# A change to a kernel

A Trainium2 kernel in Tile for eight cores. Each change is traced through the code before it is run; then its result is given, and at the end why.

## The reference

~~~python
import numpy as np
import jax
import jax.numpy as jnp
def _softmax(x, axis=-1):
    return jax.nn.softmax(x, axis=axis)
def _gelu(x):
    return jax.nn.gelu(x, approximate=True)
def _silu(x):
    return jax.nn.silu(x)
def _sigmoid(x):
    return jax.nn.sigmoid(x)
def _layernorm(x, axis=-1, eps=1e-05):
    m = jnp.mean(x, axis=axis, keepdims=True)
    v = jnp.var(x, axis=axis, keepdims=True)
    return (x - m) / jnp.sqrt(v + eps)
def _scatter_add(tgt, idx, src, axis=0):
    return tgt.at[idx].add(src)
def _segment_sum(src, seg, n):
    return jax.ops.segment_sum(src, seg, n)
kernel_name = 'mk_macaron_d1_jaxref_r8_b13800'
def setup_float32(seed: int=0):
    np.random.seed(seed)
    _w = jnp.asarray
    def _L0_attn_setup():
        import math
        import jax, jax.numpy as jnp
        import numpy as np
        HEADS = 16
        key = jax.random.key(0)
        k1, k2, k3, k4, k5 = jax.random.split(key, 5)
        B, S, D = (2, 256, 128)
        return {'x': jax.random.normal(k1, (B, S, D), dtype=jnp.float32), 'Wqkv': jax.random.normal(k2, (3 * D, D), dtype=jnp.float32) * (1.0 / math.sqrt(D)), 'bqkv': jax.random.normal(k3, (3 * D,), dtype=jnp.float32) * 0.02, 'Wo': jax.random.normal(k4, (D, D), dtype=jnp.float32) * (1.0 / math.sqrt(D)), 'bo': jax.random.normal(k5, (D,), dtype=jnp.float32) * 0.02}
    _L0_attn_in = _L0_attn_setup()
    def _L0_ffn_setup():
        import jax, jax.numpy as jnp
        import numpy as np
        D_MODEL = 128
        D_MLP = 512
        N_EXPERTS = 8
        TOP_K = 2
        BATCH = 1
        POS = 256
        key = jax.random.key(0)
        k0, k1, k2, k3, k4 = jax.random.split(key, 5)
        s = 0.02
        x = jax.random.normal(k0, (BATCH, POS, D_MODEL), jnp.float32)
        W_gate = jax.random.normal(k1, (D_MODEL, N_EXPERTS), jnp.float32) * s
        We_gate = jax.random.normal(k2, (N_EXPERTS, D_MODEL, D_MLP), jnp.float32) * s
        We_in = jax.random.normal(k3, (N_EXPERTS, D_MODEL, D_MLP), jnp.float32) * s
        We_out = jax.random.normal(k4, (N_EXPERTS, D_MLP, D_MODEL), jnp.float32) * s
        return {'x': x, 'W_gate': W_gate, 'We_gate': We_gate, 'We_in': We_in, 'We_out': We_out}
    _L0_ffn_in = _L0_ffn_setup()
    _d = {'L0_attn_x': _L0_attn_in['x'], 'L0_attn_Wqkv': _L0_attn_in['Wqkv'], 'L0_attn_bqkv': _L0_attn_in['bqkv'], 'L0_attn_Wo': _L0_attn_in['Wo'], 'L0_attn_bo': _L0_attn_in['bo'], 'L0_ffn_W_gate': _L0_ffn_in['W_gate'], 'L0_ffn_We_gate': _L0_ffn_in['We_gate'], 'L0_ffn_We_in': _L0_ffn_in['We_in'], 'L0_ffn_We_out': _L0_ffn_in['We_out']}
    _x0 = _d['L0_attn_x']
    _d['L0_attn_x'] = jax.random.normal(jax.random.fold_in(jax.random.key(0), 1), (4, 512, 128), dtype=_x0.dtype)
    del _x0
    return _d
def reference_float32(L0_attn_x, L0_attn_Wqkv, L0_attn_bqkv, L0_attn_Wo, L0_attn_bo, L0_ffn_W_gate, L0_ffn_We_gate, L0_ffn_We_in, L0_ffn_We_out):
    def _L0_attn_ref(x, Wqkv, bqkv, Wo, bo):
        import math
        import jax, jax.numpy as jnp
        import numpy as np
        HEADS = 16
        B, S, D = x.shape
        H = HEADS
        hd = D // H
        qkv = x @ Wqkv.T + bqkv
        qkv = qkv.reshape(B, H, S, 3 * hd)
        q, k, v = jnp.split(qkv, 3, axis=-1)
        scores = jnp.einsum('bhsd,bhtd->bhst', q, k) * (1.0 / math.sqrt(hd))
        attn = jax.nn.softmax(scores, axis=-1)
        vals = jnp.einsum('bhst,bhtd->bhsd', attn, v)
        vals = vals.reshape(B, S, D)
        return vals @ Wo.T + bo
    def _L0_ffn_ref(x, W_gate, We_gate, We_in, We_out):
        import jax, jax.numpy as jnp
        import numpy as np
        D_MODEL = 128
        D_MLP = 512
        N_EXPERTS = 8
        TOP_K = 2
        BATCH = 1
        POS = 256
        B, P, D = x.shape
        T = B * P
        E = W_gate.shape[1]
        h = x.reshape(T, D)
        logits = h @ W_gate
        probs = jax.nn.softmax(logits.astype(jnp.float32), axis=-1)
        topw, topi = jax.lax.top_k(probs, TOP_K)
        topw = topw / jnp.sum(topw, axis=-1, keepdims=True)
        topw = topw.astype(x.dtype)
        w_full = jnp.zeros((T, E), x.dtype).at[jnp.arange(T)[:, None], topi].add(topw)
        def per_expert(acc, params):
            Wg, Wi, Wo, we = params
            hid = jax.nn.silu(h @ Wg) * (h @ Wi)
            return (acc + hid @ Wo * we[:, None], None)
        res, _ = jax.lax.scan(per_expert, jnp.zeros((T, D), x.dtype), (We_gate, We_in, We_out, w_full.T))
        return res.reshape(B, P, D)
    x = L0_attn_x
    x = x + 0.5 * _L0_ffn_ref(_layernorm(x, axis=-1), L0_ffn_W_gate, L0_ffn_We_gate, L0_ffn_We_in, L0_ffn_We_out)
    x = x + _L0_attn_ref(_layernorm(x, axis=-1), L0_attn_Wqkv, L0_attn_bqkv, L0_attn_Wo, L0_attn_bo)
    x = x + 0.5 * _L0_ffn_ref(_layernorm(x, axis=-1), L0_ffn_W_gate, L0_ffn_We_gate, L0_ffn_We_in, L0_ffn_We_out)
    return x
_drawn_inputs = setup_float32
def setup_float32(seed=0):
    import zlib
    import numpy as np
    out = dict(_drawn_inputs(seed))
    spreads = {}
    factors = {'L0_attn_bqkv': 5.671,
     'L0_attn_bo': 2.837,
     'L0_ffn_W_gate': 8.0,
     'L0_ffn_We_gate': 7.041,
     'L0_ffn_We_in': 7.02,
     'L0_ffn_We_out': 7.017}
    for name, (base, spread) in spreads.items():
        noise = np.random.default_rng([zlib.crc32(name.encode()), seed]).standard_normal(out[name].shape)
        drawn = base * np.exp(spread * noise) if base else spread * noise
        out[name] = jnp.asarray(drawn.astype(out[name].dtype))
    for name, factor in factors.items():
        out[name] = (out[name] * factor).astype(out[name].dtype)
    return out
def setup_inputs():
    return {k: jnp.asarray(v).astype(jnp.bfloat16) for k, v in setup_float32(0).items()}
def reference(**inputs):
    out = reference_float32(**{k: v.astype(jnp.float32) for k, v in inputs.items()})
    return jax.tree.map(lambda v: v.astype(jnp.bfloat16), out)
~~~

## The kernel

This version passes the check below. Parts that the changes do not touch are left out, as marked.

~~~python
import concourse.bass as bass
import concourse.tile as tile
from concourse import mybir
from concourse.masks import make_identity
BF = mybir.dt.bfloat16
HF = mybir.dt.float16
F32 = mybir.dt.float32
ALU = mybir.AluOpType
ACT = mybir.ActivationFunctionType
AX = mybir.AxisListType
SC = 1.0 / 16.0
RS8 = float(8 ** -0.5)
COPY = {}
NK = "DDDDDDDD"
KIND = {(0, 0, 0, 128): 'DDDD', (0, 1, 0, 128): 'DDDD', (1, 0, 0, 128): 'DDDD', (1, 1, 0, 128): "DDDD"}
LOOK = 150.0
POST = ("x2h", "Ot", "rc", "vals", "vT", "vTc", "po", "x2")
PRI = {((0, 0, 0, 128), 'c'): 9000, ((0, 0, 0, 128), 'b'): 9000, ((0, 0, 0, 128), 'e'): 9000, ((0, 0, 0, 128), 'p'): 9000, (('a', 0, 0, 128), 'c'): 9000, (('a', 0, 0, 128), 'b'): 9000, (('a', 0, 0, 128), 'e'): 9000, (('a', 0, 0, 128), 'p'): 9000}
CAP = 64
BULK = ("gs", "hs", "ysp", "g", "h", "silu", "tanhg", "sg", "hcp", "mul", "mul2", "y", "nop")
MM4 = 270
DUM = "NNNNNNNNNNNNNNNNNNNNNNNNNNNNNYYYYYYYYNNNN"
NMAX = 184.0
LOADS = [l for q in range(5) for l in [(2 * q + i, k) for i in range(2) for k in range(2) if q < 4] + [(2 * q - 2 + i, 2) for i in range(2) if q]]
AHEAD = 4
def input_shard_spec():
    return {"L0_attn_x": (("core_a", "core_b"), "hbm", None)}
class Op:
    def __init__(self, eng, dur, deps, alloc, frees, table, name):
        self.eng, self.dur, self.alloc, self.frees = eng, dur, alloc, list(frees)
        self.deps = [d for d in deps if d is not None]
        self.table, self.name, self.bank = table, name, None
        self.succ, self.tail, self.start, self.end = [], 0.0, None, None
        self.flags = (False, False)
SIDE = ("xT", "xTc", "hT", "hTc", "lg", "mx", "m2", "mk", "th", "vv", "P", "ovf", "wsl", "wslc", "ysp", "ysc", "cm", "post", "wb", "hw", "y", "qk", "qkc", "v", "vc", "av", "Ot", "vT", "vTc", "po", "x2", "x2h")
RING = (2, 3, 4, 5, 6, 7)
PAIRS = (2, 4, 6)
LAT = {("PE", "PE"): 0, ("DVE", "DVE"): 127, ("ACT", "ACT"): 127, ("POOL", "POOL"): 127, ("POOL", "DVE"): 80, ("DVE", "ACT"): 200, ("ACT", "DVE"): 155, ("DVE", "PE"): 165, ("ACT", "PE"): 165}
def lat(a, b):
    return 0 if a.startswith("DMA") else LAT.get((a, b), 195 if a == "PE" else 160)
def plan(ops):
    for o in ops:
        for d in o.deps:
            d.succ.append(o)
    for o in reversed(ops):
        o.tail = o.dur + max([s.tail + lat(o.eng, s.eng) for s in o.succ], default=0.0)
    users = {}
    for o in ops:
        o.wait, o.ready = len(o.deps), 0.0
        o.prio = o.tail + PRI.get(o.group, 0.0) - (1e6 if o.fnn in ("dummy", "short") else 0.0) - 40 * o.sub
        for a in o.frees:
            users[a] = users.get(a, 0) + 1
    free = {b: 0.0 for b in RING}
    held = {}
    engt, cur, order, cols, pemode = {}, "silu", [], {0: 2200}, "f"
    todo = [o for o in ops if o.wait == 0]
    while todo:
        one = min(free.items(), key=lambda f: (f[1], f[0])) if free else None
        two = sorted((max(free[b], free[b + 1]), b) for b in PAIRS if b in free and b + 1 in free)
        cand = []
        for o in todo:
            s, bk = max(o.ready, engt.get(o.eng, 0.0)), None
            if o.side is not None:
                for e in ("DVE", "ACT") if o.eng == "PE" else ("PE",):
                    s = max(s, held.get((o.side, e), -1e3) + lat(e, o.eng))
            if o.alloc == 1:
                if one is None:
# ... lines 68 to 75 left out
            if o.table and cur != o.table:
                s = min(s + 1283, max(s, engt.get(o.eng, 0.0) + 1440))
            cand.append((s, o, bk))
        first = min(cand, key=lambda c: c[0])
        s, o, bk = max((c for c in cand if c[1].eng == first[1].eng and c[0] <= first[0] + LOOK), key=lambda c: c[1].prio)
        if o.eng == "PE":
            stream, count, mode, extra = o.pe
            tick = int((s - 1566) // 3413.3)
            hot = cols.get(tick - 1, 0) >= 3500
            run = hot and cols.get(tick - 2, 0) >= 3500
            o.dur = stream * (0.5128 if run else 0.4167 if hot else 0.8333) + extra + (130 if mode != pemode else 0)
            pemode = mode
# ... lines 88 to 116 left out
    order.sort(key=lambda o: (o.start, o.end))
# ... lines 118 to 125 left out
def build(env):
    ops = []
    E = env
    slot = [None]
    def add(eng, dur, deps, fn, *a, **k):
        alloc, frees, table, name = k.pop("alloc", 0), k.pop("frees", ()), k.pop("table", None), k.pop("name", "")
        o = Op(eng, dur, deps, alloc, frees, table, name)
        o.fn, o.fnn = (lambda: getattr(E, fn)(o, *a)), fn
        st = "b" if fn in BULK else "e" if fn in ("sc", "exp", "av") else "p" if fn in POST else "c"
        unit = a[0] if a and isinstance(a[0], tuple) else None
        o.group = (unit, st)
        o.pe = {"g": (512, 512, "f", 6), "h": (512, 512, "f", 6), "y": (512, 512, "f", 6), "wb": (512, 512, "f", 6), "hT": (128, 128, "f", 0), "vT": (128, 128, "f", 0), "po": (256, 128, "f", 0), "lg": (25, 8, "f", 15), "qk": (144, 144, "f", 0), "xT": (128, 128, "f", 0), "v": (40, 512, "v", 430), "sc": (512, 144, "r", 0), "av": (512, 512, "v", 0), "ct": (512, 512, "f", 60), "dummy": (512, 512, "f", 0), "short": (256, 256, "f", 0), "hx": (256, 256, "f", 0), "vv": (25, 8, "f", 15), "wgp": (25, 8, "f", 15), "vt": (512, 512, "v", 0), "wsl": (100, 8, "f", 15), "gs": (512, 512, "f", 6), "hs": (512, 512, "f", 6), "ysp": (512, 512, "v", 0), "cm": (256, 256, "f", 0)}.get(fn)
        part = int(name[-1]) if fn in ("ysp", "ysc", "wb", "hw") else 0
        o.side = unit[1] if fn in SIDE and (part == 0 or fn == "ysp" and part < 2) else None
        o.sub = a[1] if st == "b" and len(a) > 1 else 0
        ops.append(o)
        return o
    def pick(have, want, *a, **k):
        if have != "*" and have not in want:
            return None
        o = add(*a, **k)
        o.when = want if have == "*" else None
        o.slot = slot[0]
        return o
# ... lines 150 to 157 left out
    c4 = add("POOL", 2130, [c3], "pads", name="pads")
    guards = []
    wgp = add("PE", 40, [gld, c0], "wgp", alloc=1, name="wgp")
    wgc = add("DVE", 75, [wgp], "wgc", wgp, frees=[wgp], name="wgc")
    def copy(key, fn, dur, src, *a, act=175, also=(), frees=()):
        way, slot[0] = COPY.get((key, fn) + a, "V"), (key, fn) + a
        got = [
            pick(way, "V", "DVE", dur, [src, *also], fn, key, *a, src, "DVE", name=f"{fn}{key}" + "".join(map(str, a))),
            pick(way, "A", "ACT", act, [src, *also], fn, key, *a, src, "ACT", name=f"{fn}A{key}" + "".join(map(str, a))),
        ]
        for o in got:
            if o:
                o.frees = list(frees)
        return got
    def ln_t(key, deps, both, raw=None):
# ... lines 173 to 178 left out
        xT = copy(key, "xTc", 135, t)
# ... lines 180 to 184 left out
    def glu(key, e, kind, g, h):
# ... lines 186 to 196 left out
        ]
    def pairs(key, lg, mx, th, w, h):
        n = key[0]
        mk = add("DVE", 130, [mx], "mk", key, lg, name=f"mk{key}")
# ... lines 201 to 212 left out
        hs, ys, cm = [], [], None
# ... lines 214 to 225 left out
    def ffn(key, deps):
        n, nt = key[0], key[3]
        MM4, A4, D4, P4 = 4 * max(28, nt / 1.95) + 6, 50 + nt / 0.3, 65 + nt / 0.24, 100 + 8 * nt
        few = len(KIND[key]) == 4
        xT, rs, hT = ln_t(key, deps[-1:], not few, deps[0] if n else None)
        nr = add("POOL", 175, [rs], "nrs", key, name=f"nr{key}")
        lg = add("PE", 40, xT + [wgc if n else gld], "lg", key, name=f"lg{key}")
        mx = add("DVE", 80, [lg], "mx", key, lg, name=f"mx{key}")
        bs = add("DVE", 190, [mx, nr], "bs", key, name=f"bs{key}")
        m2 = add("DVE", 130, [mx], "m2", key, lg, name=f"m2{key}")
        th = add("ACT", 245, [bs], "th", key, lg, name=f"th{key}")
        w = add("DVE", 80, [th, m2], "w", key, name=f"w{key}")
        if few:
            return pairs(key, lg, mx, th, w, hT)
        hw = []
        for f in range(2):
            wb = add("PE", MM4, [w], "wb", key, f, alloc=f, name=f"wb{key}{f}")
            hw.append(add("DVE", D4, [wb], "hw", key, f, wb, frees=[wb] if f else [], name=f"hw{key}{f}"))
        ys, hs = [], []
        for e in range(8):
            wd = wld[e] if n == 0 else [None] * 3
            kind, slot[0] = KIND[key][e], (key, e)
            g = add("PE", MM4, hT + [wd[0], hs[e - AHEAD] if e >= AHEAD else None], "g", key, e, alloc=1, name=f"g{key}{e}")
            h = add("PE", MM4, [hw[e // 4], wd[1]], "h", key, e, alloc=1, name=f"h{key}{e}")
            hs.append(h)
            ms = glu(key, e, kind, g, h)
            ys.append(add("PE", 270, ms + [hw[0], wd[2]], "y", key, e, name=f"y{key}{e}"))
        p = add("DVE", 210, ys, "post", key, name=f"post{key}")
        return p
    def attn(t, x1, consts, bq):
        key = ("a", t, 0, 128)
        xT, rs, hT = ln_t(key, [x1], True)
        tr, qcs = {}, {}
        for qk in (1, 0):
            q = add("PE", 65, xT + [consts], "qk", key, qk, name=f"qk{key}{qk}")
            qc = [add("DVE", 282, [q, rs, bq], "qkc", key, qk, name=f"qkc{key}{qk}")]
            qcs[qk] = qc
            if qk:
                tr[1] = add("DVE", 200, qc, "qkT", key, 1, 0, 128, name=f"tr{key}1a")
            else:
                tr[0] = add("DVE", 602, qc, "qkT", key, 0, 0, 512, name=f"tr{key}0")
        tr[2] = add("DVE", 470, [tr[1]], "qkT", key, 1, 128, 512, name=f"tr{key}1b")
        sq = add("POOL", 650, qcs[0] + qcs[1], "nsq", key, name=f"nsq{key}")
        guards.append(add("DVE", 370, [sq], "nmx", key, name=f"nmx{key}"))
        v = add("PE", 450, hT + [consts], "v", key, name=f"v{key}")
        vc = add("DVE", 210, [v], "vc", key, v, name=f"vc{key}")
        o = x1
        for c in range(4):
            sc = add("PE", 280, [tr[0], tr[1] if c == 0 else tr[2]], "sc", key, c, alloc=4, name=f"sc{key}{c}")
            es = [add("ACT", 904, [sc], "exp", key, c, hh, sc, frees=[(sc, hh)], table="exp", name=f"ex{key}{c}{hh}") for hh in range(2)]
            o = add("PE", 290, es + [vc, o], "av", key, c, name=f"av{key}{c}")
        ot = add("DVE", 600, [o], "Ot", key, name=f"Ot{key}")
        rc = add("DVE", 170, [ot], "rc", key, name=f"rc{key}")
        vl = add("DVE", 205, [rc], "vals", key, name=f"vl{key}")
        vt = add("PE", 60, [vl], "vT", key, name=f"vT{key}")
        vtc = copy(key, "vTc", 135, vt)
        po = add("PE", 130, vtc, "po", key, name=f"po{key}")
        return [add("DVE", 210, [po], f, key, po, name=f"{f}{key}") for f in ("x2h", "x2")]
    full = [(0, t, 0, 128) for t in range(2)]
    f1 = [ffn(full[t], [xld[t]]) for t in range(2)]
    ct = add("PE", 300, [cld, c3, c4], "ct", alloc=1, name="ct")
    bq = add("POOL", 470, [c4, add("DMAb", 14000, [], "nop", name="ldb")], "bqc", name="bq")
    cc = add("DVE", 700, [ct], "cc", ct, frees=[ct], name="cc")
    x2s = [attn(t, f1[t], cc, bq) for t in range(2)]
    ends = [ffn((1, t, 0, 128), x2s[t]) for t in range(2)]
    ends[0] = [ends[0], add("DVE", 140, guards, "flg", name="flg")]
    ends[1] = [ends[1]]
    for t in range(2):
        if len(KIND[(1, t, 0, 128)]) == 4:
            add("DVE", 210, ends[t], "post", (1, t, 0, 128), name=f"post{(1, t, 0, 128)}")
    after = [f1[0]] + [o for o in ops if o.fnn == "sc" for _ in range(2)] + [o for o in ops if o.fnn in ("mx", "vals", "aggr", "rstd") and o.group[0][0] != 0]
    early = next(o for o in ops if o.fnn == "lg")
    for i in range(len(DUM)):
        slot[0] = ("dummy", i)
        d = pick(DUM[i], "Y", "PE", 135 if i >= len(after) else 270, [after[i] if i < len(after) else early], "short" if i >= len(after) else "dummy", i, alloc=1, name=f"dum{i}")
        if d:
            d.frees, d.group, d.sub = [d], ("dummy", "d"), i
    return ops
class Emit:
    def __init__(self, tc, ins, pools):
        self.tc, self.nc = tc, tc.nc
        self.cp, self.wp, self.dp, pp = pools
        nc, cp = self.nc, self.cp
        self.ps = pp.tile([128, 8, 512], F32, name="ps")
        x_d = ins["L0_attn_x"]
        self.x_in = cp.tile([128, 2, 128], BF, name="x_in")
# ... lines 312 to 314 left out
        self.wgate = cp.tile([128, 8], BF, name="wgate")
        nc.scalar.dma_start(out=self.wgate[:], in_=ins["L0_ffn_W_gate"][:, :])
        wqkv_d, bqkv_d = ins["L0_attn_Wqkv"], ins["L0_attn_bqkv"]
        self.wqkv_n = cp.tile([128, 4, 128], BF, name="wqkv_n")
        self.brow = cp.tile([1, 512], BF, name="brow")
        self.wg, self.wi, self.we = [[cp.tile([128, 4, 128] if k == 2 else [128, 512], BF, name=f"w{k}{e}") for e in range(8)] for k in range(3)]
        for e, k in LOADS:
            src, t = ins[("L0_ffn_We_gate", "L0_ffn_We_in", "L0_ffn_We_out")[k]][e], (self.wg, self.wi, self.we)[k][e]
            nc.sync.dma_start(out=t[:], in_=src.rearrange("(p c) d -> p c d", c=4) if k == 2 else src)
        nc.sync.dma_start(out=self.wqkv_n[:, 0:3, :], in_=wqkv_d.rearrange("(c p) d -> p c d", p=128))
        nc.sync.dma_start(out=self.wqkv_n[:, 3, :], in_=ins["L0_attn_Wo"][:, :])
        nc.sync.dma_start(out=self.brow[:, 0:384], in_=bqkv_d[:].unsqueeze(0))
        nc.sync.dma_start(out=self.brow[:, 384:512], in_=ins["L0_attn_bo"][:].unsqueeze(0))
        self.ball = cp.tile([128, 384], BF, name="ball")
        nc.sync.dma_start(out=self.ball[:], in_=bqkv_d[:].unsqueeze(0).broadcast_to([128, 384]))
        self.idh = cp.tile([128, 128], HF, name="idh")
        make_identity(nc, self.idh[:])
        self.tri = cp.tile([128, 128], HF, name="tri")
        nc.gpsimd.memset(self.tri[:], 2.0)
        nc.gpsimd.affine_select(out=self.tri[:], in_=self.tri[:], compare_op=ALU.is_ge, fill=0.0, base=0, pattern=[[1, 128]], channel_multiplier=-1)
        nc.gpsimd.affine_select(out=self.tri[:], in_=self.tri[:], compare_op=ALU.not_equal, fill=1.0, base=0, pattern=[[1, 128]], channel_multiplier=-1)
        self.cmat = cp.tile([128, 128], HF, name="cmat")
        self.wgm = cp.tile([128, 8], HF, name="wgm")
        self.mhalf = cp.tile([128, 1], F32, name="mhalf")
        nc.vector.memset(self.mhalf[:], -0.5)
        self.warm = cp.tile([128, 1], F32, name="warm")
        self.load("silu")
        self.dum = cp.tile([128, 512], BF, name="dum")
        nc.vector.memset(self.dum[:], 0.0)
        for i in range(6):
            nc.tensor.matmul(self.ps[:, 7, :], lhsT=self.dum[:, 0:128], rhs=self.dum[:], start=True, stop=True)
        self.ones = cp.tile([1, 128], BF, name="ones")
        nc.vector.memset(self.ones[:], 1.0)
        self.wqk9 = cp.tile([128, 2, 16, 9], BF, name="wqk9")
        self.bqk = cp.tile([128, 2, 16, 9], BF, name="bqk")
        self.wv = cp.tile([128, 16, 8], BF, name="wv")
        self.woT = cp.tile([128, 128], BF, name="woT")
        self.bv = cp.tile([128, 4, 8], BF, name="bv")
        self.idb = cp.tile([128, 128], BF, name="idb")
        self.vp = [cp.tile([128, 4, 4, 32], BF, name=f"vp{t}") for t in range(2)]
        self.qkp = [cp.tile([128, 2, 16, 32], BF, name=f"qkp{t}") for t in range(2)]
        nc.vector.tensor_scalar(self.cmat[:], self.idh[:], -1.0 / 128, None, op0=ALU.add)
        self.x1 = cp.tile([128, 2, 128], F32, name="x1")
        self.x2_ = cp.tile([128, 2, 128], F32, name="x2")
        self.x3a = cp.tile([128, 130], BF, name="x3a")
        self.x3b = cp.tile([128, 128], BF, name="x3b")
        self.nrm = cp.tile([128, 6], F32, name="nrm")
        nc.gpsimd.memset(self.nrm[:], 0.0)
        self.d = {}
    def mid_consts(self, o):
        nc = self.nc
        self.slots = self.cp.tile([128, 4, CAP], HF, name="slots")
        nc.gpsimd.iota(self.slots[:], pattern=[[0, 4], [2, CAP]], base=1, channel_multiplier=0, allow_small_or_imprecise_dtypes=True)
    def load(self, table):
        self.nc.scalar.activation(self.warm[:], self.mhalf[:], ACT.Exp if table == "exp" else ACT.Silu)
    def late_consts(self, o):
        nc = self.nc
        self.slot = self.cp.tile([128, 1], F32, name="slot")
        for p in (0, CAP):
            nc.gpsimd.iota(self.slot[p:p + CAP, :], pattern=[[0, 1]], base=1, channel_multiplier=2, allow_small_or_imprecise_dtypes=True)
        nc.gpsimd.tensor_copy(self.idb[:], self.idh[:])
        nc.gpsimd.memset(self.x3a[:, 128:130], 0.0)
    def pads(self, o):
        nc = self.nc
        nc.gpsimd.memset(self.wqk9[:], 0.0)
        nc.gpsimd.memset(self.bqk[:, 0], 0.0)
        nc.gpsimd.memset(self.bqk[:, 1], 1.0)
        for t in range(2):
            nc.gpsimd.memset(self.qkp[t][:].bitcast(F32), 0.0)
            nc.gpsimd.memset(self.vp[t][:].bitcast(F32), 0.0)
            nc.gpsimd.memset(self.vp[t][:, :, :, 8:9], 1.0)
    def dummy(self, o, i):
        self.nc.tensor.matmul(self.bank(o), lhsT=self.dum[:, 0:128], rhs=self.dum[:], start=True, stop=True)
    def short(self, o, i):
        self.nc.tensor.matmul(self.bank(o, 256), lhsT=self.dum[:, 0:128], rhs=self.dum[:, 0:256], start=True, stop=True)
    def side(self, key, a, b):
        return self.ps[:, key[1], a:b]
    def bank(self, o, n=512):
        return self.ps[:, o.bank, 0:n]
    def src(self, key):
        n, t, p0, nt = key
        return (self.x_in if n in (0, 3) else self.x1 if n == "a" else self.x2_)[p0:p0 + nt, t, :]
    def til(self, pool, shape, dt, base, key, sub="", **k):
        r = pool.tile(shape, dt, tag=base, name=base, **k)
        self.d[(base, key, sub)] = r
        return r
    def row(self, w, dt, base, key, **k):
        r = self.til(self.wp, [128, w], dt, base, key, **k)[key[2]:key[2] + key[3], :]
        self.d[(base, key, "")] = r
        return r
    def nop(self, o):
        pass
    def bn(self, o, key):
        self.nc.vector.bn_stats(self.row(6, F32, "st", key), self.src(key))
    def aggr(self, o, key):
        self.nc.vector.bn_aggr(self.row(2, F32, "mv", key), self.d["st", key, ""])
    def ve(self, o, key):
        self.nc.vector.tensor_scalar_add(self.row(1, F32, "ve", key), self.d["mv", key, ""][:, 1:2], 1e-5)
    def rstd(self, o, key):
        self.nc.gpsimd.tensor_tensor(self.row(1, F32, "rs", key), self.d["ve", key, ""], self.mhalf[key[2]:key[2] + key[3], :], op=ALU.pow)
    def norm(self, o, key):
        self.nc.vector.tensor_scalar(self.row(128, HF, "h", key), self.src(key), self.d["mv", key, ""][:, 0:1], self.d["rs", key, ""], op0=ALU.subtract, op1=ALU.mult)
    def ident(self, key):
        s = slice(key[2], key[2] + key[3])
        return self.idh[s, s]
    def wgp(self, o):
        self.nc.tensor.matmul(self.bank(o, 8), lhsT=self.cmat[:], rhs=self.wgate[:], start=True, stop=True)
    def wgc(self, o, p):
        self.nc.vector.tensor_copy(self.wgm[:], self.bank(p, 8))
    def x2h(self, o, key, po):
        self.nc.vector.tensor_add(self.row(128, HF, "xc", (1, key[1], 0, 128)), self.side(key, 128, 256), self.x1[:, key[1], :])
    def cen(self, o, key):
        self.nc.vector.tensor_scalar(self.row(128, HF, "xc", key), self.src(key), self.d["mv", key, ""][:, 0:1], None, op0=ALU.subtract)
    def nrs(self, o, key):
        self.nc.gpsimd.tensor_scalar(self.row(1, F32, "nr", key), self.d["rs", key, ""], -0.5, None, op0=ALU.mult)
    def xT(self, o, key):
        self.nc.tensor.transpose(self.side(key, 0, 64).bitcast(HF), self.d["xc", key, ""], self.ident(key))
    def xTc(self, o, key, e, eng="DVE"):
        self.move(eng, self.til(self.wp, [128, 128], HF, "xT", key)[:], self.side(key, 0, 64).bitcast(HF))
    def hT(self, o, key):
        self.nc.tensor.transpose(self.side(key, 0, 64).bitcast(HF), self.d["h", key, ""], self.ident(key))
    def move(self, eng, dst, src):
        if eng == "ACT":
            self.nc.scalar.activation(dst, src, ACT.Copy)
        else:
            self.nc.vector.tensor_copy(dst, src)
    def hTc(self, o, key, e, eng="DVE"):
        self.move(eng, self.til(self.wp, [128, key[3]], HF, f"hT{key[3]}", key, bufs=6)[:], self.side(key, 0, 64).bitcast(HF))
    def gT(self, key):
        return self.d[f"hT{key[3]}", key, ""]
    def lgb(self, lg, key):
        return self.side(key, 64, 72)
    def lg(self, o, key):
        self.nc.tensor.matmul(self.lgb(o, key), lhsT=self.d["xT", key, ""][:], rhs=self.wgm[:] if key[0] == 1 else self.wgate[:], start=True, stop=True)
    def mx(self, o, key, lg):
        self.nc.vector.max(self.row(8, F32, "mx", key), self.lgb(lg, key))
    def bs(self, o, key):
        mx = self.d["mx", key, ""]
        self.nc.vector.tensor_scalar(self.row(1, F32, "bs", key), mx[:, 0:1], mx[:, 1:2], self.d["nr", key, ""], op0=ALU.add, op1=ALU.mult)
    def m2(self, o, key, lg):
        self.nc.vector.tensor_scalar(self.row(8, F32, "m2", key), self.lgb(lg, key), self.d["mx", key, ""][:, 1:2], 0.5 * self.sc_(key), op0=ALU.is_ge, op1=ALU.mult)
    def th(self, o, key, lg):
        self.nc.scalar.activation(self.row(8, F32, "th", key), self.lgb(lg, key), ACT.Tanh, bias=self.d["bs", key, ""], scale=self.d["rs", key, ""])
    def w(self, o, key):
        self.nc.vector.scalar_tensor_tensor(self.row(8, HF, "w", key), self.d["th", key, ""], 1.0, self.d["m2", key, ""], op0=ALU.add, op1=ALU.mult)
    def wbp(self, o, key, f):
        return self.bank(o) if f else self.side(key, 0, 512)
    def wb(self, o, key, f):
        w, nt = self.d["w", key, ""], key[3]
        for i in range(4):
            self.nc.tensor.matmul(self.wbp(o, key, f)[:, i * nt:(i + 1) * nt], lhsT=w[:, 4 * f + i:4 * f + i + 1].broadcast_to([nt, 128]), rhs=self.ident(key), start=True, stop=True)
    def hw(self, o, key, f, wb):
        nt = key[3]
        hw = self.til(self.wp, [128, 4, nt], HF, f"hw{f}_{nt}", key)
        self.d["hw", key, f] = hw
        self.nc.vector.tensor_tensor(hw[:], self.wbp(wb, key, f).rearrange("p (e t) -> p e t", e=4), self.gT(key)[:].unsqueeze(1).broadcast_to([128, 4, nt]), op=ALU.mult)
    def g(self, o, key, e):
        nt = key[3]
        for c in range(4):
            self.nc.tensor.matmul(self.bank(o)[:, c * nt:(c + 1) * nt], lhsT=self.wg[e][:, c::4], rhs=self.gT(key)[:], start=True, stop=True)
    def h(self, o, key, e):
        nt = key[3]
        for c in range(4):
            self.nc.tensor.matmul(self.bank(o)[:, c * nt:(c + 1) * nt], lhsT=self.wi[e][:, c::4], rhs=self.d["hw", key, e // 4][:, e % 4, :], start=True, stop=True)
    def mid(self, base, key, e):
        r = self.til(self.dp, [128, 512], HF, base, key, e)[:, 0:4 * key[3]]
        self.d[base, key, e] = r
        return r
    def hidden(self, key, e):
        r = self.til(self.dp, [128, 512], HF, "hid", key, e)
        self.d["hid", key, e] = r[:, 0:512]
        return r[:, 0:512]
    def silu(self, o, key, e, g):
        self.nc.scalar.activation(self.mid("s", key, e), self.bank(g, 4 * key[3]), ACT.Silu)
    def tanhg(self, o, key, e, g):
        self.nc.scalar.activation(self.mid("tg", key, e), self.bank(g, 4 * key[3]), ACT.Tanh, scale=0.5)
    def sg(self, o, key, e, g):
        self.nc.vector.scalar_tensor_tensor(self.mid("s", key, e), self.d["tg", key, e], 1.0, self.bank(g, 4 * key[3]), op0=ALU.add, op1=ALU.mult)
    def mul(self, o, key, e, h):
        hid, s = self.hidden(key, e), self.d["s", key, e]
        if KIND.get(key, NK)[e] == "U":
            self.nc.vector.scalar_tensor_tensor(hid, s, 0.5 * self.sh(key), self.bank(h, 4 * key[3]), op0=ALU.mult, op1=ALU.mult)
        else:
            self.nc.vector.scalar_tensor_tensor(hid, s, self.sh(key), self.bank(h, 4 * key[3]), op0=ALU.mult, op1=ALU.mult)
    def hcp(self, o, key, e, h):
        self.nc.scalar.activation(self.mid("hc", key, e), self.bank(h, 4 * key[3]), ACT.Copy, scale=self.sh(key) * (0.5 if KIND[key][e] == "T" else 1.0))
    def mul2(self, o, key, e):
        eng = self.nc.vector if KIND[key][e] == "E" else self.nc.gpsimd
        eng.tensor_tensor(self.hidden(key, e), self.d["s", key, e], self.d["hc", key, e], op=ALU.mult)
    def sc_(self, key):
        return 1.0 if len(KIND.get(key, NK)) == 4 else SC
    def sh(self, key):
        return SC / self.sc_(key)
    def acc(self, key, n):
        return self.ps[key[2]:key[2] + key[3], key[1], 0:n]
    def y(self, o, key, e):
        hid, nt = self.d["hid", key, e], key[3]
        for c in range(4):
            self.nc.tensor.matmul(self.acc(key, 128), lhsT=hid[:, c * nt:(c + 1) * nt], rhs=self.we[e][:, c, :], start=(o.flags[0] and c == 0), stop=(o.flags[1] and c == 3))
    def post(self, o, key):
        n, t, p0, nt = key
        out = self.x1[p0:p0 + nt, t, :] if n in (0, 3) else (self.x3a, self.x3b)[t][p0:p0 + nt, 0:128]
        self.nc.vector.scalar_tensor_tensor(out, self.acc(key, 128), 0.5 / SC, self.src(key), op0=ALU.mult, op1=ALU.add)
    def ct(self, o):
        nc = self.nc
        p = self.bank(o).bitcast(BF)
        for c in range(4):
            nc.tensor.transpose(p[:, c * 128:(c + 1) * 128], self.wqkv_n[:, c, :], self.idb[:])
        b4 = self.brow[:, 0:384].rearrange("o (c jj x) -> o jj c x", c=4, jj=4)
        for jj in range(4):
            nc.tensor.matmul(self.bank(o)[32 * jj:32 * jj + 32, 256:288].rearrange("p (c x) -> p c x", c=4), lhsT=self.ones[:, 0:32], rhs=b4[:, jj, :, 16:24], start=True, stop=True)
    def cc(self, o, ct):
        nc = self.nc
        p = self.bank(ct).bitcast(BF)
        pv = p[:, 0:384].rearrange("p (j x) -> p j x", x=24)
        for qk in (1, 0):
            nc.vector.tensor_copy(self.wqk9[:, qk, :, 0:8], pv[:, :, 8 * qk:8 * qk + 8])
        nc.vector.tensor_copy(self.wv[:], pv[:, :, 16:24])
        nc.vector.tensor_copy(self.woT[:], p[:, 384:512])
        nc.vector.tensor_copy(self.bv[:], self.bank(ct)[:, 256:288].rearrange("p (c x) -> p c x", c=4))
    def bqc(self, o):
        for qk in range(2):
            self.nc.gpsimd.tensor_copy(self.bqk[:, qk, :, 0:8], self.ball[:].rearrange("p (j x) -> p j x", x=24)[:, :, 8 * qk:8 * qk + 8])
    def qkr(self, key, qk):
        return self.side(key, 208 - 144 * qk, 352 - 144 * qk).rearrange("p (j x) -> p j x", x=9)
    def qk(self, o, key, qk):
        out = self.qkr(key, qk)
        self.nc.tensor.matmul(out, lhsT=self.d["xT", key, ""][:], rhs=self.wqk9[:, qk], start=True, stop=True)
    def qkc(self, o, key, qk):
        self.nc.vector.scalar_tensor_tensor(self.qkp[key[1]][:, qk, :, 0:9], self.qkr(key, qk), self.d["rs", key, ""], self.bqk[:, qk], op0=ALU.mult, op1=ALU.add)
    def qkT(self, o, key, qk, c0, c1):
        if (f"qkT{qk}", key, "") not in self.d:
            self.d[f"qkT{qk}", key, ""] = self.cp.tile([128, 512], BF, name=f"qkT{qk}_{key[1]}")
        self.nc.vector.transpose(self.d[f"qkT{qk}", key, ""][:, c0:c1], self.qkp[key[1]][:, qk].rearrange("p j x -> p (j x)")[:, c0:c1])
    def nsq(self, o, key):
        q = self.qkp[key[1]][:].rearrange("p a j x -> p (a j) x")[:, :, 0:8]
        self.nc.gpsimd.tensor_tensor(self.til(self.wp, [128, 32, 8], F32, "nsq", key)[:], q, q, op=ALU.mult)
    def nmx(self, o, key):
        n2 = self.til(self.wp, [128, 32], F32, "n2", key)
        self.nc.vector.tensor_reduce(n2[:], self.d["nsq", key, ""][:], axis=AX.X, op=ALU.add)
        self.nc.vector.tensor_reduce(self.nrm[:, key[1]:key[1] + 1], n2[:], axis=AX.X, op=ALU.max)
    def ovf(self, o, key):
        i = 2 + 2 * key[0] + key[1]
        vm = self.row(1, F32, "vm", key)
        self.nc.vector.tensor_reduce(vm, self.side(key, 72, 80), axis=AX.X, op=ALU.max)
        self.nc.vector.tensor_scalar(self.nrm[:, i:i + 1], vm, 2.0 * CAP + 0.5, 1e4, op0=ALU.subtract, op1=ALU.mult)
    def flg(self, o):
        top = self.wp.tile([128, 1], F32, name="topn")
        self.nc.vector.tensor_reduce(top[:], self.nrm[:, 0:6], axis=AX.X, op=ALU.max)
        self.nc.vector.tensor_scalar(self.x3a[:, 128:129], top[:], 1e30, None, op0=ALU.min)
    def mk(self, o, key, lg):
        self.nc.vector.tensor_scalar(self.row(8, HF, "mk", key), self.lgb(lg, key), self.d["mx", key, ""][:, 1:2], None, op0=ALU.is_ge)
    def vv(self, o, key):
        self.nc.tensor.matmul(self.side(key, 72, 80), lhsT=self.tri[:], rhs=self.d["mk", key, ""], start=True, stop=True)
    def P(self, o, key, f):
        if ("Pm", key, "") not in self.d:
            self.til(self.wp, [128, 8, CAP], HF, "Pm", key)
        self.nc.vector.tensor_tensor(self.d["Pm", key, ""][:, 4 * f:4 * f + 4, :], self.slots[:], self.side(key, 72 + 4 * f, 76 + 4 * f).unsqueeze(2).broadcast_to([128, 4, CAP]), op=ALU.is_equal)
    def hx(self, o, key, f):
        self.nc.tensor.matmul(self.bank(o, 256), lhsT=self.d["h", key, ""], rhs=self.d["Pm", key, ""][:, 4 * f:4 * f + 4, :].rearrange("p e j -> p (e j)"), start=True, stop=True)
    def hXc(self, o, key, f, b, eng):
        if ("hX", key, "") not in self.d:
            self.til(self.wp, [128, 8, CAP], HF, "hX", key)
        self.move(eng, self.d["hX", key, ""][:, 4 * f:4 * f + 4, :].rearrange("p e j -> p (e j)"), self.bank(b, 256))
    def vt(self, o, key):
        mk = self.d["mk", key, ""]
        for p in range(4):
            for i in range(2):
                self.nc.tensor.matmul(self.bank(o)[CAP * i:CAP * i + CAP, 128 * p:128 * p + 128], lhsT=mk[:, 2 * p + i:2 * p + i + 1].broadcast_to([128, CAP]), rhs=self.tri[:], start=True, stop=True)
    def PT(self, o, key, vt):
        self.til(self.wp, [128, 4, 128], HF, "PT", key)
        self.nc.vector.tensor_scalar(self.d["PT", key, ""][:].rearrange("p a t -> p (a t)"), self.bank(vt), self.slot[:], None, op0=ALU.is_equal)
    def wsl(self, o, key):
        for p in range(4):
            self.nc.tensor.matmul(self.side(key, 80 + 2 * p, 82 + 2 * p), lhsT=self.d["Pm", key, ""][:, 2 * p:2 * p + 2, :].rearrange("p e j -> p (e j)"), rhs=self.d["w", key, ""][:, 2 * p:2 * p + 2], start=True, stop=True)
    def wslc(self, o, key):
        w = self.til(self.wp, [128, 4], F32, "wsc", key)
        s = self.side(key, 80, 88).rearrange("p (a e) -> p a e", e=2)
        for e in range(2):
            self.nc.vector.tensor_copy(w[64 * e:64 * e + 64, :], s[64 * e:64 * e + 64, :, e])
    def pair(self, o, key, e, ws):
        for i in range(2):
            for c in range(4):
                a = 256 * i + CAP * c
                self.nc.tensor.matmul(self.bank(o)[:, a:a + CAP], lhsT=ws[2 * e + i][:, c::4], rhs=self.d["hX", key, ""][:, 2 * e + i, :], start=True, stop=True)
    def gs(self, o, key, e):
        self.pair(o, key, e, self.wg)
    def hs(self, o, key, e):
        self.pair(o, key, e, self.wi)
    def ybank(self, o, key, f):
        return (self.ps[:, o.bank, 0:256] if f else self.side(key, 128, 384)).rearrange("p (a d) -> p a d", a=2)
    def ysp(self, o, key, e, first):
        hid, out = self.d["hid", key, e], self.ybank(first or o, key, e // 2)
        for c in range(4):
            for i in range(2):
                a = 256 * i + CAP * c
                self.nc.tensor.matmul(out[CAP * i:CAP * i + CAP, e % 2, :], lhsT=hid[:, a:a + CAP], rhs=self.we[2 * e + i][:, c, :], start=(c == 0), stop=(c == 3))
    def ysc(self, o, key, f, y, eng):
        if ("ysc", key, "") not in self.d:
            self.til(self.wp, [128, 4, 128], HF, "ysc", key)
        src, q = self.ybank(y, key, f), slice(2 * f, 2 * f + 2)
        ys, w = self.d["ysc", key, ""][:, q, :], self.d["wsc", key, ""][:, q]
        if eng == "ACT":
            for p in range(2):
                self.nc.scalar.activation(ys[:, p, :], src[:, p, :], ACT.Copy, scale=w[:, p:p + 1])
        else:
            self.nc.vector.tensor_tensor(ys, src, w.unsqueeze(2).broadcast_to([128, 2, 128]), op=ALU.mult)
    def cm(self, o, key, f):
        for p in (2 * f, 2 * f + 1):
            self.nc.tensor.matmul(self.acc(key, 128), lhsT=self.d["PT", key, ""][:, p, :], rhs=self.d["ysc", key, ""][:, p, :], start=(p == 0), stop=(p == 3))
    def v(self, o, key):
        pv = self.side(key, 352, 480).rearrange("p (h c d) -> p h c d", h=4, c=4)
        wv = self.wv[:].rearrange("p (c jj) x -> p jj c x", jj=4)
        for h in range(4):
            for jj in range(4):
                self.nc.tensor.matmul(pv[32 * jj:32 * jj + 32, h], lhsT=self.gT(key)[:, 32 * h:32 * h + 32], rhs=wv[:, jj], start=True, stop=True)
    def vc(self, o, key, v):
        pv = self.side(key, 352, 480).rearrange("p (h c d) -> p h c d", h=4, c=4)
        self.nc.vector.tensor_tensor(self.vp[key[1]][:, :, :, 0:8], pv, self.bv[:].unsqueeze(1).broadcast_to([128, 4, 4, 8]), op=ALU.add)
    def sc(self, o, key, c):
        kT, qT = self.d["qkT1", key, ""], self.d["qkT0", key, ""]
        for h in (0, 1, 2, 3):
            self.nc.tensor.matmul(self.ps[:, o.banks[h // 2] + h % 2, :], lhsT=kT[32 * h:32 * h + 9, c * 128:(c + 1) * 128], rhs=qT[32 * h:32 * h + 9, :], start=True, stop=True)
    def exp(self, o, key, c, hh, sc):
        P = self.til(self.dp, [128, 1024], BF, "P", key, (c, hh), bufs=8)
        b = sc.banks[hh]
        self.nc.scalar.activation(P[:], self.ps[:, b:b + 2, :].rearrange("p b n -> p (b n)"), ACT.Exp, scale=RS8)
    def av(self, o, key, c):
        for h in range(4):
            P = self.d["P", key, (c, h // 2)]
            self.nc.tensor.matmul(self.ps[32 * h:32 * h + 32, key[1], :], lhsT=self.vp[key[1]][:, h, c, :], rhs=P[:, (h % 2) * 512:(h % 2 + 1) * 512], start=(c == 0), stop=(c == 3))
    def Ot(self, o, key):
        self.nc.vector.transpose(self.row(512, F32, "Ot", key), self.acc(key, 512))
        self.d["Ot", key, ""] = self.d["Ot", key, ""].rearrange("p (j d) -> p j d", d=32)
    def rc(self, o, key):
        self.nc.vector.reciprocal(self.row(16, F32, "rc", key), self.d["Ot", key, ""][:, :, 8])
    def vals(self, o, key):
        self.nc.vector.tensor_tensor(self.row(128, HF, "vals", key).rearrange("p (j d) -> p j d", d=8), self.d["Ot", key, ""][:, :, 0:8], self.d["rc", key, ""].unsqueeze(2).broadcast_to([key[3], 16, 8]), op=ALU.mult)
    def vT(self, o, key):
        self.nc.tensor.transpose(self.side(key, 0, 64).bitcast(HF), self.d["vals", key, ""], self.ident(key))
    def vTc(self, o, key, vt, eng="DVE"):
        self.move(eng, self.til(self.wp, [128, key[3]], HF, f"vT{key[3]}", key)[:], self.side(key, 0, 64).bitcast(HF))
    def po(self, o, key):
        p = self.side(key, 128, 256)
        self.nc.tensor.matmul(p, lhsT=self.d[f"vT{key[3]}", key, ""][:], rhs=self.woT[:], start=True, stop=False)
        self.nc.tensor.matmul(p, lhsT=self.ones[:, 0:key[3]], rhs=self.brow[:, 384:512], start=False, stop=True)
    def x2(self, o, key, po):
        s = slice(key[2], key[2] + key[3])
        self.nc.vector.tensor_add(self.x2_[s, key[1], :], self.side(key, 128, 256), self.x1[s, key[1], :])
class Slot:
    def __init__(self, bank, flags=(False, False)):
        self.bank, self.flags = bank, flags
def normed(em, K):
    for f in ("bn", "aggr", "ve", "cen", "rstd", "xT"):
        getattr(em, f)(None, K)
    em.xTc(None, K, None)
    em.norm(None, K)
    em.hT(None, K)
    em.hTc(None, K, None)
    em.nrs(None, K)
def dense(em, K):
    normed(em, K)
    em.lg(Slot(7), K)
    em.mx(None, K, Slot(7))
    em.bs(None, K)
    em.m2(None, K, Slot(7))
    em.th(None, K, Slot(7))
    em.w(None, K)
    for f in range(2):
        em.wb(Slot(2 + f), K, f)
        em.hw(None, K, f, Slot(2 + f))
    for e in range(8):
        b = 2 + 2 * (e % 2)
        em.g(Slot(b), K, e)
        em.h(Slot(b + 1), K, e)
        em.silu(None, K, e, Slot(b))
        em.mul(None, K, e, Slot(b + 1))
        em.y(Slot(None, (e == 0, e == 7)), K, e)
    em.post(None, K)
def guarded(em, t):
    nc, key, K = em.nc, ("a", t, 0, 128), (2, t, 0, 128)
    dense(em, (3, t, 0, 128))
    normed(em, key)
    for qk in range(2):
        em.qk(None, key, qk)
        em.qkc(None, key, qk)
        em.qkT(None, key, qk, 0, 512)
    em.v(None, key)
    em.vc(None, key, None)
    kT, qT = em.d["qkT1", key, ""], em.d["qkT0", key, ""]
    mm = em.wp.tile([128, 4, 4], F32, name="mm")
    mx = em.wp.tile([128, 4, 4, 32], BF, name="mxp")
    nc.vector.memset(mx[:], 0.0)
    for c in range(4):
        for h in range(4):
            b = 2 + (4 * c + h) % 4
            nc.tensor.matmul(em.ps[:, b, :], lhsT=qT[32 * h:32 * h + 9, c * 128:(c + 1) * 128], rhs=kT[32 * h:32 * h + 9, :], start=True, stop=True)
            nc.vector.tensor_reduce(mm[:, c, h:h + 1], em.ps[:, b, :], axis=AX.X, op=ALU.max)
    nc.vector.tensor_scalar_mul(mx[:, :, :, 8], mm[:], -1.0)
    for c in range(4):
        nc.tensor.matmul(em.ps[:, 6, c * 128:(c + 1) * 128], lhsT=mx[:, c].rearrange("p h x -> p (h x)"), rhs=em.idb[:], start=True, stop=True)
    qs = em.wp.tile([128, 512], BF, name="qs")
    nc.vector.tensor_tensor(qs[:], em.ps[:, 6, :], qT[:], op=ALU.add)
    em.d["qkT0", key, ""] = qs
    for c in range(4):
# ... lines 720 to 722 left out
        for hh in range(2):
            em.exp(None, key, c, hh, sc)
        em.av(None, key, c)
    em.d["qkT0", key, ""] = qT
    em.Ot(None, key)
    em.rc(None, key)
    em.vals(None, key)
    em.vT(Slot(6), key)
    em.vTc(None, key, Slot(6))
    em.po(Slot(7), key)
    em.x2(None, key, Slot(7))
    dense(em, K)
def kernel(tc, ins, outs):
# ... lines 736 to 738 left out
    with (
        tc.tile_pool(name="const", bufs=1) as cp,
        tc.tile_pool(name="work", bufs=4) as wp,
        tc.tile_pool(name="deep", bufs=12) as dp,
        tc.tile_pool(name="psum", bufs=1, space=bass.MemoryType.PSUM) as pp,
    ):
        every = [cp.tile([128, 8, 130], BF, name="every0"), nc.dram_tensor("every1", [8, 128, 128], BF)]
# ... lines 746 to 749 left out
        ):
# ... lines 751 to 754 left out
            top, one = cp.tile([128, 1], BF, name="top"), cp.tile([1, 1], F32, name="one")
            flag = cp.tile([1, 1], mybir.dt.int32, name="flag")
            def peak():
                nc.vector.tensor_reduce(top[:], every[0][:, :, 128], axis=AX.X, op=ALU.max)
            def check():
                nc.tensor.matmul(em.ps[0:1, 0, 0:128], lhsT=top[:], rhs=em.idb[:], start=True, stop=True)
                nc.vector.tensor_reduce(one[:], em.ps[0:1, 0, 0:128], axis=AX.X, op=ALU.max)
                nc.vector.tensor_scalar(flag[:], one[:], NMAX, None, op0=ALU.is_gt)
            def send(c, t):
                sent.append(c.remote_dma_broadcast_einops(every[t][:], (em.x3a, em.x3b)[t][:], remote_sem=c.sems[t], repeat="R p f -> S R p f" if t else "R p f -> S p R f"))
            def store(c, t):
                c.wait_inc(c.sems[t], sent[t], acquire=[every[t][:]])
                if t:
                    nc.sync.dma_start(out=out.rearrange("b (u t p) d -> t (b u) (p d)", u=2, t=2)[1], in_=every[1][:].rearrange("r p d -> r (p d)"), cond=pid == 0)
                else:
                    nc.sync.dma_start(out=ov[t], in_=every[t][:, :, 0:128], cond=pid == 0)
# ... lines 771 to 788 left out
        with tc.If(unsafe == 1, preferred_fallthrough_block=False):
            with (
                tc.tile_pool(name="gwork", bufs=2) as em.wp,
                tc.tile_pool(name="gdeep", bufs=2) as em.dp,
# ... lines 793 to 803 left out
~~~

## The check

Each version is built for the chip and then run in the instruction-level simulator with its race detector on. The run must end, and the outputs must be finite and agree with the reference within bounds. A version can fail by a data race, a semaphore race, a deadlock, NaN or inf, wrong values, a read of memory that it has not written, or a refusal by the build. The simulator fills memory that was never written with NaN and refuses most reads of bytes that still belong to an earlier tile. Tile gives a tile its slot at its first write; tiles of one tag take their slots in the order in which the code first writes them, while other ready work may be reordered; a deadlock over slots is found when the kernel is built. The race detector takes semaphore waits and drains, with what follows from them, as order. Queue order serves between TensorE's matmuls and transposes, except in the row-tile case below; on another engine it does not order a compute instruction's write after an earlier compute instruction's read, whatever the distance. It also counts as data races, when nothing orders them, two engines on one PSUM bank and 32-partition quadrant, reads included; two matmuls from different row tiles of one tiling mode into one bank and quadrant; and two Pool instructions in which different Q7 cores both read or both write the same 16 partitions, the cores being counted from each operand's start partition. A wait on an engine's compute instruction covers its earlier compute instructions. Most reads of SBUF or PSUM bytes last written under another tensor's name are refused, padding included.

## Change 1, to the kernel above

~~~diff
--- before.py
+++ after.py
@@ -19,7 +19,7 @@
 CAP = 64
 BULK = ("gs", "hs", "ysp", "g", "h", "silu", "tanhg", "sg", "hcp", "mul", "mul2", "y", "nop")
 MM4 = 270
-DUM = "NNNNNNNNNNNNNNNNNNNNNNNNNNNNNYYYYYYYYNNNN"
+DUM = "NNNNNNNNNNNNNNNNNNNNNNNNNNNNNNNNNNNNNNNNN"
 NMAX = 184.0
 LOADS = [l for q in range(5) for l in [(2 * q + i, k) for i in range(2) for k in range(2) if q < 4] + [(2 * q - 2 + i, 2) for i in range(2) if q]]
 AHEAD = 4
@@ -32,7 +32,7 @@
         self.table, self.name, self.bank = table, name, None
         self.succ, self.tail, self.start, self.end = [], 0.0, None, None
         self.flags = (False, False)
-SIDE = ("xT", "xTc", "hT", "hTc", "lg", "mx", "m2", "mk", "th", "vv", "P", "ovf", "wsl", "wslc", "ysp", "ysc", "cm", "post", "wb", "hw", "y", "qk", "qkc", "v", "vc", "av", "Ot", "vT", "vTc", "po", "x2", "x2h")
+SIDE = ("xT", "xTc", "hT", "hTc", "lg", "mx", "m2", "mk", "th", "vv", "P", "ovf", "wsl", "wslc", "ysp", "ysc", "cm", "post", "wb", "hw", "y", "qk", "qkc", "kc", "v", "vc", "av", "Ot", "vT", "vTc", "po", "x2", "x2h")
 RING = (2, 3, 4, 5, 6, 7)
 PAIRS = (2, 4, 6)
 LAT = {("PE", "PE"): 0, ("DVE", "DVE"): 127, ("ACT", "ACT"): 127, ("POOL", "POOL"): 127, ("POOL", "DVE"): 80, ("DVE", "ACT"): 200, ("ACT", "DVE"): 155, ("DVE", "PE"): 165, ("ACT", "PE"): 165}
@@ -258,7 +258,10 @@
         tr, qcs = {}, {}
         for qk in (1, 0):
             q = add("PE", 65, xT + [consts], "qk", key, qk, name=f"qk{key}{qk}")
-            qc = [add("DVE", 282, [q, rs, bq], "qkc", key, qk, name=f"qkc{key}{qk}")]
+            if qk:
+                qc = copy(key, "kc", 250, q, act=260, also=(rs, c4))
+            else:
+                qc = [add("DVE", 282, [q, rs, bq], "qkc", key, qk, name=f"qkc{key}{qk}")]
             qcs[qk] = qc
             if qk:
                 tr[1] = add("DVE", 200, qc, "qkT", key, 1, 0, 128, name=f"tr{key}1a")
@@ -284,7 +287,7 @@
     full = [(0, t, 0, 128) for t in range(2)]
     f1 = [ffn(full[t], [xld[t]]) for t in range(2)]
     ct = add("PE", 300, [cld, c3, c4], "ct", alloc=1, name="ct")
-    bq = add("POOL", 470, [c4, add("DMAb", 14000, [], "nop", name="ldb")], "bqc", name="bq")
+    bq = add("POOL", 235, [c4, add("DMAb", 14000, [], "nop", name="ldb")], "bqc", name="bq")
     cc = add("DVE", 700, [ct], "cc", ct, frees=[ct], name="cc")
     x2s = [attn(t, f1[t], cc, bq) for t in range(2)]
     ends = [ffn((1, t, 0, 128), x2s[t]) for t in range(2)]
@@ -346,7 +349,7 @@
         self.ones = cp.tile([1, 128], BF, name="ones")
         nc.vector.memset(self.ones[:], 1.0)
         self.wqk9 = cp.tile([128, 2, 16, 9], BF, name="wqk9")
-        self.bqk = cp.tile([128, 2, 16, 9], BF, name="bqk")
+        self.bqk = cp.tile([128, 16, 9], BF, name="bqk")
         self.wv = cp.tile([128, 16, 8], BF, name="wv")
         self.woT = cp.tile([128, 128], BF, name="woT")
         self.bv = cp.tile([128, 4, 8], BF, name="bv")
@@ -377,10 +380,10 @@
     def pads(self, o):
         nc = self.nc
         nc.gpsimd.memset(self.wqk9[:], 0.0)
-        nc.gpsimd.memset(self.bqk[:, 0], 0.0)
-        nc.gpsimd.memset(self.bqk[:, 1], 1.0)
+        nc.gpsimd.memset(self.bqk[:], 0.0)
         for t in range(2):
             nc.gpsimd.memset(self.qkp[t][:].bitcast(F32), 0.0)
+            nc.gpsimd.memset(self.qkp[t][:, 1, :, 8:9], 1.0)
             nc.gpsimd.memset(self.vp[t][:].bitcast(F32), 0.0)
             nc.gpsimd.memset(self.vp[t][:, :, :, 8:9], 1.0)
     def dummy(self, o, i):
@@ -533,15 +536,20 @@
         nc.vector.tensor_copy(self.woT[:], p[:, 384:512])
         nc.vector.tensor_copy(self.bv[:], self.bank(ct)[:, 256:288].rearrange("p (c x) -> p c x", c=4))
     def bqc(self, o):
-        for qk in range(2):
-            self.nc.gpsimd.tensor_copy(self.bqk[:, qk, :, 0:8], self.ball[:].rearrange("p (j x) -> p j x", x=24)[:, :, 8 * qk:8 * qk + 8])
+        self.nc.gpsimd.tensor_copy(self.bqk[:, :, 0:8], self.ball[:].rearrange("p (j x) -> p j x", x=24)[:, :, 0:8])
     def qkr(self, key, qk):
         return self.side(key, 208 - 144 * qk, 352 - 144 * qk).rearrange("p (j x) -> p j x", x=9)
     def qk(self, o, key, qk):
         out = self.qkr(key, qk)
         self.nc.tensor.matmul(out, lhsT=self.d["xT", key, ""][:], rhs=self.wqk9[:, qk], start=True, stop=True)
     def qkc(self, o, key, qk):
-        self.nc.vector.scalar_tensor_tensor(self.qkp[key[1]][:, qk, :, 0:9], self.qkr(key, qk), self.d["rs", key, ""], self.bqk[:, qk], op0=ALU.mult, op1=ALU.add)
+        self.nc.vector.scalar_tensor_tensor(self.qkp[key[1]][:, qk, :, 0:9], self.qkr(key, qk), self.d["rs", key, ""], self.bqk[:], op0=ALU.mult, op1=ALU.add)
+    def kc(self, o, key, q, eng):
+        out, src, rs = self.qkp[key[1]][:, 1, :, 0:8], self.qkr(key, 1)[:, :, 0:8], self.d["rs", key, ""]
+        if eng == "ACT":
+            self.nc.scalar.activation(out, src, ACT.Copy, scale=rs)
+        else:
+            self.nc.vector.tensor_scalar(out, src, rs, None, op0=ALU.mult)
     def qkT(self, o, key, qk, c0, c1):
         if (f"qkT{qk}", key, "") not in self.d:
             self.d[f"qkT{qk}", key, ""] = self.cp.tile([128, 512], BF, name=f"qkT{qk}_{key[1]}")
@@ -697,7 +705,7 @@
     normed(em, key)
     for qk in range(2):
         em.qk(None, key, qk)
-        em.qkc(None, key, qk)
+        em.kc(None, key, None, "DVE") if qk else em.qkc(None, key, qk)
         em.qkT(None, key, qk, 0, 512)
     em.v(None, key)
     em.vc(None, key, None)
~~~

### Trace

1. The hunks in order.
   - `DUM` becomes all `N`, so the eight short filler matmuls disappear.
   - `SIDE` gains `"kc"`.
   - In `attn` the key side (`qk` = 1) uses `copy(key, "kc", ...)` in place of `qkc`.
   - The planned duration of `bq` is halved.
   - `bqk` shrinks from `[128, 2, 16, 9]` to `[128, 16, 9]`.
   - `pads` zeroes `bqk` whole and sets `qkp[t][:, 1, :, 8:9]` to 1.0.
   - `bqc` copies only the query bias, `qkc` adds `bqk[:]`, and `kc` is new.
   - `guarded` calls `kc` for keys.

2. Do the missing fillers break anything? `pick("N", "Y", ...)` returns None because `"N"` is not in `"Y"`, and `if d:` skips it. The fillers wrote ring banks from `self.dum` and nobody read the results. `self.dum` is still written by its memset and used by the six start matmuls. What changes is PE warmth and the planned order. Banks come from `plan`, which is partly left out; the printed part keeps dependencies by `o.wait`. No value is lost.

3. Does the call to `kc` match its signature? `copy` looks up `COPY.get((key, "kc"), "V")`, which gives `"V"`, and adds one DVE op with arguments `key, q, "DVE"`. Emission calls `kc(o, key, q, "DVE")`, which fits `kc(self, o, key, q, eng)`. The ACT entry is None. `Op` filters None from `deps`, and `qcs[0] + qcs[1]` as well as both `qkT` dependency lists pass through that filter. `guarded` calls `em.kc(None, key, None, "DVE")`, also four arguments. The call closes.

4. Is the new operand legal? `qkr(key, 1)` is columns 64 to 208 of the side bank, viewed as 16 by 9 and cut to 16 by 8. The read is fp32 from PSUM on VectorE. The scalar `rs` is a `[128, 1]` fp32 row in SBUF, and the output is bf16 in SBUF at `[128, 16, 8]`. There is one tensor input from PSUM, which is within the limit of one in the Trainium skill's PSUM page. All operands start at partition 0. Legal.

5. Who writes column 8 of the keys? Formerly `qkc` wrote nine columns: the projection's column 8 is 0, because `wqk9` is zeroed and only 0:8 filled, and `bqk[:, 1]` added 1.0. Now `pads` zeroes `qkp[t]` and then writes 1.0 to 16 elements per partition, at j * 32 + 8 of the key half: 8, 264 for a middle j, 488 for the last. `kc` writes only 0:8 of each group, so the 1.0 survives `attn` and also `guarded`. Columns 9 to 31 stay 0 from the memset. `qkT` therefore reads only written bytes. Query column 8 is 0 * rs + 0 = 0, since `bqk` is zeroed whole and `bqc` fills only 0:8.

6. Is the new memset ordered? Both Pool memsets start at partition 0, so each core touches its own 16 partitions. Tile tracks the overlap within `qkp[t]` and gives the later `kc` and `qkT` their waits on Pool. In the plan, `kc` carries `c4` (the pads) and `rs`, and `q` waits on `cc` through `ct`, which also needs `c4`. So `kc` is emitted after `pads` and after its matmul.

7. Can `kc` meet TensorE in the side bank? The bank is `ps[:, t]`. The old `qkc` read the same bank at the same place; the read by `kc` covers bytes inside that range. The second projection writes 208:352 of that same bank, and Tile serializes a pair of engines on one bank within the one tensor `ps`. `SIDE` adds only planned time. No unordered pair appears.

8. Is dropping the key bias harmless? The usual argument is that q·(k + b) adds a constant along the softmax axis. Does b stay constant over keys here? The reference does `qkv.reshape(B, H, S, 3 * hd)` with no transpose. With S = 512, D = 128 and 16 heads, a head is 32 rows, each cut into 16 chunks of 24. A key's position is 16 * row + j, and its bias is `bqkv[24 * j + 8 : 24 * j + 16]`. It depends on j.

9. Does the kernel lay out keys that way? `ball` is viewed as `(j x)` with x = 24, and the removed copy for `qk` = 1 took x 8 to 15 for every j. After `qkT`, column j * 32 + r of `kT` holds key (r, j), so `sc` with c = 0 covers j 0 to 3 and c = 3 covers j 12 to 15. `av` accumulates over all four c. The softmax sums over all sixteen j, so the dropped term q·b[j] / sqrt(8) differs between keys and does not cancel. Nothing later adds it back; `cc` and `bv` touch only values.

10. How large is it? `bqkv` has spread 0.02 * 5.671 = 0.113. With q near unit spread, the score error is about 0.113 per j. A head averages 512 keys with about 190 effective, so attention values are about 0.073 and their error about 0.008, unchanged in scale by `Wo`. With `x1` near 2, that is about 0.4 percent of the normalized input to the second FFN.

11. Does the second FFN enlarge it? Gate weights of spread 0.16 give logits of spread about 1.8, so the shift is about 0.008 between two logits. The gap between second and third of eight is about 0.68 on average, so about 1 percent of 2048 tokens change their second expert, each by an error near 0.9 against outputs near 2.6. Over the output this is roughly 3 to 4 percent in root mean square, several times what fp16 and bf16 rounding causes. The bounds are not printed, so size against bound stays open.

12. Weighing. Structure, ordering, initialization and legality all close. The only fault met is numeric and certain on every schedule: the key bias depends on the key index and is gone. Whether the bounds catch it is uncertain. The forecast is finite but wrong values, with real room for a pass.

Verdict before the run: it gives wrong values (chance of passing: 42 in 100).

### Result

The version gave wrong values.

~~~text
AssertionError: relative error 2.995061e-02 > 2e-2
assert 0.029950609582442413 < 0.02
~~~

## Trying a fix

Steps 8 and 9 found it: `kc` drops a key bias that depends on j. Step 11 estimated 3 to 4 percent; the message reports 2.995061e-02 against 2e-2. The repair adds columns 8:16 of `ball` in `kc`, in the unused ACT branch too, and waits for `bq`.

~~~diff
--- before.py
+++ after.py
@@ -260,5 +260,5 @@
             q = add("PE", 65, xT + [consts], "qk", key, qk, name=f"qk{key}{qk}")
             if qk:
-                qc = copy(key, "kc", 250, q, act=260, also=(rs, c4))
+                qc = copy(key, "kc", 282, q, act=260, also=(rs, bq))
             else:
                 qc = [add("DVE", 282, [q, rs, bq], "qkc", key, qk, name=f"qkc{key}{qk}")]
@@ -547,8 +547,10 @@
     def kc(self, o, key, q, eng):
         out, src, rs = self.qkp[key[1]][:, 1, :, 0:8], self.qkr(key, 1)[:, :, 0:8], self.d["rs", key, ""]
+        bk = self.ball[:].rearrange("p (j x) -> p j x", x=24)[:, :, 8:16]
         if eng == "ACT":
             self.nc.scalar.activation(out, src, ACT.Copy, scale=rs)
+            self.nc.gpsimd.tensor_tensor(out, out, bk, op=ALU.add)
         else:
-            self.nc.vector.tensor_scalar(out, src, rs, None, op0=ALU.mult)
+            self.nc.vector.scalar_tensor_tensor(out, src, rs, bk, op0=ALU.mult, op1=ALU.add)
     def qkT(self, o, key, qk, c0, c1):
         if (f"qkT{qk}", key, "") not in self.d:
~~~

The DVE branch computes projection times `rs` plus the same bf16 bias as the version that passed, and column 8 keeps its 1.0 from `pads`, so the keys match that version. `guarded` uses the same method. All three views are `[128, 16, 8]`, only one of them in PSUM, and no tile is added. Tile orders the read of `ball` after its DMA. What remains is the plan without fillers, which the failed run already built and ran. Chance of passing: 94 in 100.

The patched version passed the check.

The pass confirms the cause: the key bias was the one missing term. The DVE branch cures it; the change gives up only its bias-free keys. The patched version was not run on a chip, and with `COPY` empty no run took the ACT branch. The forecast's "which the failed run already built and ran" is false: 282 and `bq` in `also` alter the plan's input. `kc` reads nothing that `bqc` writes, so `bq` adds planned order only.

## Why change 1 failed

Softmax ignores a term only where it is equal for all keys of a query. That rule is arithmetic, and whether it applies is decided by the reference's reshape, which gives each of the sixteen pieces of a row its own slice of `bqkv`. Before the change, the second copy in `bqc` and `self.bqk[:, qk]` in `qkc` added that slice, in `attn` and `guarded` alike. The omission is in the arithmetic, so a chip would compute the same wrong scores.

The trace in hindsight. Steps 8 and 9 decided it, and recounted they hold: 32 rows of 16 pieces give 512 keys, and c = 0 to 3 covers j 0 to 15. Only step 9's aside that "`cc` and `bv` touch only values" is false as worded: `cc` also fills `wqk9` and `woT`, though the one bias it writes, `bv`, is the value bias.

Step 11's "about 1 percent of 2048 tokens" is too high by its own numbers: a shift of mean size 0.008 closes the gap only half the time, so 0.004 / 0.68 gives about 0.6 percent and, with its own 0.9 and 2.6, about 2.7 percent error. That is still near the reported value. No run separated the routing switches from the direct error.

Step 11's "several times what fp16 and bf16 rounding causes" was a guess; the runs show only that the patched version stays within the bound. Step 1 calls all eight fillers short, which rests on the partly left-out `ln_t`. The result settles step 11's open doubt about the bound: 2e-2.

To carry over. When a change drops a key bias because softmax cancels constants, follow the reference's reshape to see whether that bias is the same for every key of a softmax row. Where a top-k routing stage follows, estimate the expert switches as well as the direct error.
